# A change to a kernel

A Trainium2 kernel in raw Bass. Each change is traced through the code before it is run; then its result is given, and at the end why.

## The inputs

From the reference program:

~~~python
kernel_name = 'mk_adaln_d1_jaxref_r4_bde05e'
_drawn_inputs = setup_inputs
def setup_inputs(seed: int=0):
    np.random.seed(seed)
    _w = jnp.asarray
    def _L0_attn_setup():
        import jax, jax.numpy as jnp
        import numpy as np
        ROPE_THETA = 10000.0
        def _apply_rope(x, theta=ROPE_THETA):
            L, d_k = (x.shape[-2], x.shape[-1])
            inv_freq = 1.0 / theta ** (jnp.arange(0, d_k, 2, dtype=jnp.float32) / d_k)
            ang = jnp.arange(L, dtype=jnp.float32)[:, None] * inv_freq[None, :]
            ang = jnp.repeat(ang, 2, axis=-1)
            xr = x.reshape(x.shape[:-1] + (d_k // 2, 2))
            rot = jnp.stack((-xr[..., 1], xr[..., 0]), axis=-1).reshape(x.shape)
            return x * jnp.cos(ang) + rot * jnp.sin(ang)
        key = jax.random.key(seed)
        k1, k2, k3 = jax.random.split(key, 3)
        B, L, D = (2, 512, 512)
        std_qkv = np.sqrt(2.0 / (D + 3 * D)).astype(np.float32)
        std_o = np.sqrt(2.0 / (D + D)).astype(np.float32)
        return {'x': jax.random.normal(k1, (B, L, D), dtype=jnp.float32), 'W_qkv': jax.random.normal(k2, (3 * D, D), dtype=jnp.float32) * std_qkv, 'W_o': jax.random.normal(k3, (D, D), dtype=jnp.float32) * std_o}
    _L0_attn_in = _L0_attn_setup()
    def _L0_ffn_setup():
        import jax, jax.numpy as jnp
        import numpy as np
        TOP_K = 2
        key = jax.random.key(seed)
        k0, k1, k2, k3 = jax.random.split(key, 4)
        B, S, D, E, H = (4, 256, 512, 16, 256)
        x = jax.random.normal(k0, (B, S, D), jnp.float32) * 0.02
        Wg = jax.random.normal(k1, (E, D), jnp.float32) * 0.02
        balance_bias = jnp.zeros((E,), jnp.float32)
        W1 = jax.random.normal(k2, (E, D, H), jnp.float32) * 0.02
        W2 = jax.random.normal(k3, (E, H, D), jnp.float32) * 0.02
        return {'x': x, 'Wg': Wg, 'balance_bias': balance_bias, 'W1': W1, 'W2': W2}
    _L0_ffn_in = _L0_ffn_setup()
    _L0_c = _w((lambda *s: np.random.randn(*s).astype(np.float32) * 0.05)(4, 512))
    _L0_wmod = _w((lambda *s: np.random.randn(*s).astype(np.float32) * 0.05)(512, 6 * 512) * 512 ** (-0.5))
    _d = {'L0_attn_x': _L0_attn_in['x'], 'L0_attn_W_qkv': _L0_attn_in['W_qkv'], 'L0_attn_W_o': _L0_attn_in['W_o'], 'L0_ffn_Wg': _L0_ffn_in['Wg'], 'L0_ffn_balance_bias': _L0_ffn_in['balance_bias'], 'L0_ffn_W1': _L0_ffn_in['W1'], 'L0_ffn_W2': _L0_ffn_in['W2'], 'L0_c': _L0_c, 'L0_wmod': _L0_wmod}
    _x0 = _d['L0_attn_x']
    _d['L0_attn_x'] = jax.random.normal(jax.random.fold_in(jax.random.key(seed), 1), (4, 1024, 512), dtype=_x0.dtype)
    del _x0
    return _d
def setup_inputs(seed=0):
    import zlib
    import numpy as np
    out = dict(_drawn_inputs(seed))
    spreads = {'L0_ffn_balance_bias': (0.0, 0.8)}
    factors = {'L0_attn_W_qkv': 3.076,
     'L0_attn_W_o': 2.773,
     'L0_ffn_Wg': 4.448,
     'L0_ffn_W1': 4.239,
     'L0_ffn_W2': 4.152}
    for name, (base, spread) in spreads.items():
        noise = np.random.default_rng([zlib.crc32(name.encode()), seed]).standard_normal(out[name].shape)
        drawn = base * np.exp(spread * noise) if base else spread * noise
        out[name] = jnp.asarray(drawn.astype(out[name].dtype))
    for name, factor in factors.items():
        out[name] = (out[name] * factor).astype(out[name].dtype)
    return out
~~~

## The kernel

This version passes the check below. Parts that the changes do not touch are left out, as marked.

~~~python
import concourse.bass as bass
from concourse import mybir
from contextlib import ExitStack
B, L, D, H = 4, 1024, 512, 16
DH = D // H
E, F = 16, 256
P = 128
NT = L // P
TT = B * NT
C = D // P
HG = 4
G = H // HG
QC = 512
NQC = L // QC
EPS = 1e-5
SCALE = 1.0 / float(DH) ** 0.5
MROW = 3 * DH
STEPS = 24
GROUPS = B * G
BANKS = 7
PROBS = 4
PRIMED = 1
def project_step(i, t):
    return STEPS * (i - 1) + 3 * t - 13
def norm_step(b, t):
    return project_step(G * b, t) - 4
# ... lines 27 to 35 left out
PROJECT = {project_step(i, t): (i, t) for i in range(GROUPS) for t in range(NT)}
TURN = {step + 2: it for step, it in PROJECT.items()}
NORM_A = {norm_step(b, t): (b, t) for b in range(B) for t in range(NT)}
# ... lines 39 to 46 left out
SECOND = {second_step(b, t): (b, t) for b in range(B) for t in range(NT)}
SECOND_STAT = {step + 1: bt for step, bt in SECOND.items()}
SECOND_H = {step + 2: bt for step, bt in SECOND.items()}
SECOND_T = {step + 3: bt for step, bt in SECOND.items()}
SECOND_L = {step + 4: bt for step, bt in SECOND.items()}
# ... lines 52 to 63 stand in the diff
    i, n = divmod(step, STEPS)
    return sum(SUMS[n % 2::2]) * i + sum(SUMS[n % 2:n + 1:2])
# ... lines 66 to 69 left out
    if step in SCORE:
# ... lines 71 to 73 left out
        if step in table:
            major, minor = table[step]
            uses.append((kind, (2 if kind in ("max_turn", "den") else NT) * major + minor))
    if step in SCORE:
        uses.append(("max", NM * SCORE[step][0] + SCORE[step][1] + 1))
    if step in PROJECT:
# ... lines 80 to 83 left out
    handed, bank, before = [-1] * BANKS, {}, {}
    for k, use in enumerate(RING):
# ... lines 86 to 91 left out
        before[use] = handed[bank[use]]
        handed[bank[use]] = k
    return bank, before
BANK, BEFORE = place_uses()
SLOTS = -(-(2 * B * L + E * (P - 1)) // P)
assert SLOTS % 4 == 0
SA, CA, GA, SB, CB, GB = range(6)
MB_S, MB_C = 0, 1
def adaln_block(nc, x, w_qkv_t, w_o_t, wg_t, bal, w1, w2, c_t, w_mod, ident, masks, rope, k_ones,
                counts, tok_ids, earlier_t, out):
    f32, f32r, bf16 = mybir.dt.float32, mybir.dt.float32r, mybir.dt.bfloat16
    i32, u32 = mybir.dt.int32, mybir.dt.uint32
    ALU, ACT, AX = mybir.AluOpType, mybir.ActivationFunctionType, mybir.AxisListType
    ds = bass.ds
    mod_dram = nc.dram_tensor("mod_dram", [6, B, D], f32, kind="Internal").ap()
    w_dram = nc.dram_tensor("w_dram", [2, G, P, C, 384], f32, kind="Internal").ap()
# ... lines 108 to 111 left out
    with ctx:
        def sem(name):
            return ctx.enter_context(nc.semaphore(name))
# ... lines 115 to 120 left out
        ident_f = keep("ident_f", [P, P])
        logits = keep("logits", [P, TT, E])
        with ExitStack() as part:
            def sb(name, shape, dt=f32):
                return part.enter_context(nc.sbuf_tensor(name, shape, dt))
            w_parts = sb("w_parts", [P, 2, 2, C, 384], f32r)
            h_hi = sb("h_hi", [P, C, L], f32r)
            h_lo = sb("h_lo", [P, C, L], f32r)
            stack_t = sb("stack_t", [P, 2, 2, HG, L], f32r)
            parts = sb("parts", [P, 4, 2 * P], f32r)
            v_tok = sb("v_tok", [P, 2, NT, HG, DH])
            probs = sb("probs", [P, PROBS, 2, QC])
            prob_sum = sb("prob_sum", [P, 2, 2, QC])
            ones = sb("ones", [P, DH])
            y_t = sb("y_t", [P, G, L])
            w_out = sb("w_out", [P, G, D])
            w_gate = sb("w_gate", [P, C, E])
            trig = sb("trig", [P, 2, 2, NT, DH])
            masks_b = sb("masks_b", [P, 2, P], bf16)
            ident_b = sb("ident_b", [P, P], bf16)
# ... lines 141 to 147 stand in the diff
            h2 = sb("h2", [P, D])
            h2_t = sb("h2_t", [P, C, P])
            rope_a = sb("rope_a", [P, 2, 2 * P])
# ... lines 151 to 159 left out
            max_tok = sb("max_tok", [P, NT // 2, MROW + 2 * HG])
            c_sb = sb("c_sb", [P, C, B])
            c_exp = sb("c_exp", [P, C, B])
# ... lines 163 to 282 stand in the diff
                sem("stat_step"), sem("rstd_step"), sem("rstd_pow"), sem("rstd_ready"))
            stat_ready, x_hat_ready, h_scaled = sem("stat_ready"), sem("x_hat_ready"), sem("h_scaled")
            ht_ps, ht_hi, ht_lo = sem("ht_ps"), sem("ht_hi"), sem("ht_lo")
            qkv_ps, rope_terms, v_ready, roped = sem("qkv_ps"), sem("rope_terms"), sem("v_ready"), sem("roped")
# ... lines 287 to 301 left out
            x1_out, h2_out = sem("x1_out"), sem("h2_out")
            PIECES = 6
            stack_dram = nc.dram_tensor("stack_dram", [GROUPS * G, P, 4, 2 * P], f32, kind="Internal").ap()
            with nc.Block() as block:
# ... lines 306 to 316 stand in the diff
                    def load_x(b, t):
                        u = b * NT + t
# ... lines 319 to 337 stand in the diff
                                .then_inc(mod2_in, 16)
# ... lines 339 to 346 left out
                    def parts_to_dram(i, j):
                        sp.wait_ge(parts_lo, NT * i + 2 * j + 2)
                        sp.dma_start(stack_dram[G * i + j, :, :, :], parts[:, :, :].bitcast(f32)).then_inc(stack_out, 16)
                    def stack_parts(i, j):
# ... lines 351 to 356 stand in the diff
                        for k, pieces in enumerate(((0, 2), (1, 2), (0, 3))):
                            for s, piece in enumerate(pieces):
# ... lines 359 to 367 stand in the diff
                            load_x(*LOAD_X[step])
                        if step in LOAD_W:
                            load_w(LOAD_W[step])
# ... lines 371 to 387 left out
                def _(pe):
# ... lines 389 to 413 left out
                    def first_norm(b, t):
# ... lines 415 to 417 left out
                        for c in range(C):
                            mm = nc.tensor.transpose(ring[:, BANK[use], c * P:c * P + P],
                                                     x_hat[:, c * P:c * P + P], ident_f[:, :])
                        mm.then_inc(ht_ps, 1)
                    def project(i, t):
# ... lines 423 to 435 stand in the diff
                        mm.then_inc(qkv_ps, 1)
# ... lines 437 to 444 left out
                    def score_rows(i, m):
# ... lines 446 to 448 left out
                        diagonal = kc == qt // 4
# ... lines 450 to 455 stand in the diff
                                              stack_t[0:MROW, i % 2, 1, h, kc * 512:kc * 512 + width],
# ... lines 457 to 488 left out
                    def values(step):
# ... lines 490 to 494 left out
                            pe.wait_ge(v_ready, NT * (i + 1))
# ... lines 496 to 501 stand in the diff
                                                  start=first, stop=last)
                        mm.then_inc(pv_done, 1)
# ... lines 504 to 531 left out
                    def gate_logits(b, t):
# ... lines 533 to 535 left out
                        for c in range(C):
# ... lines 537 to 543 stand in the diff
                            score_rows(SCORE[step][0], SCORE[step][1])
# ... lines 545 to 565 left out
                def _(act):
                    def exponentials(step):
# ... lines 568 to 573 stand in the diff
                        bank = BANK["columns", 2 * step]
                        nc.scalar.activation(probs[:, step % PROBS, :, q0:QC], ring[:, bank:bank + 2, q0:QC], ACT.Exp)\
                            .then_inc(exp_ready, 1)
                    def normalise(b, t):
# ... lines 578 to 580 left out
                        act.wait_ge(rstd_ready, u + 1)
                        nc.scalar.activation(x_hat[:, :], x_in[:, u % 2, :], ACT.Identity, bias=rstd[:, u % 2, 2:3],
                                             scale=rstd[:, u % 2, 1:2]).then_inc(x_hat_ready, 1)
# ... lines 584 to 595 stand in the diff
                        act.wait_ge(h_scaled, C * (u + 1))
                        nc.scalar.copy(h_hi[:, :, t * P:t * P + P], turned).then_inc(ht_hi, 1)
# ... lines 598 to 604 left out
                    def high_parts(i, t):
# ... lines 606 to 611 left out
                        nc.scalar.copy(parts[:, 0:4:2, cols],
                                       ring[:, BANK[use], 0:2 * P].rearrange("p (s n) -> p s n", s=2)).then_inc(parts_hi, 1)
# ... lines 614 to 619 stand in the diff
                        nc.scalar.copy(stack_t[MROW:MROW + 2 * HG, i % 2, 0, :, half * QC:half * QC + QC],
                                       row.unsqueeze(1).to_broadcast([2 * HG, HG, QC])).then_inc(max_in, 1)
                    def take_output(i, qc):
# ... lines 623 to 628 stand in the diff
                        act.wait_ge(den_ps, 2 * i + qc + 1)
                        den = ring[:, BANK[use], :]
                        nc.scalar.activation(den, den, ACT.Ln).then_inc(den_log, 1)
                    def reciprocal(i, qc):
                        use = ("den", 2 * i + qc)
                        act.wait_ge(den_log, 2 * i + qc + 1)
                        den = ring[:, BANK[use], :]
                        nc.scalar.activation(den, den, ACT.Exp, scale=-1.0).then_inc(den_exp, 1)
# ... lines 637 to 643 left out
                    def take_logits(b, t):
# ... lines 645 to 656 stand in the diff
                            high_parts(*TURN[step])
# ... lines 658 to 671 left out
                def _(dve):
# ... lines 673 to 783 left out
                    def second_normalise(b, t):
# ... lines 785 to 791 left out
                        nc.vector.scalar_tensor_tensor(out=h2[:, :], in0=x1[:, u % 2, :],
                                                       scalar=mean_var2[:, u % 2, 0:1], in1=mod_b[:, MB_C, :],
                                                       op0=ALU.subtract, op1=ALU.mult).then_inc(x_hat2, 1)
                        dve.wait_ge(rstd2_ready, u + 1)
                        dve.wait_ge(x_hat2, u + 1)
# ... lines 797 to 803 stand in the diff
                            maximum(SCORE[step][0], SCORE[step][1])
# ... lines 805 to 825 left out
                def _(pool):
# ... lines 827 to 847 left out
                    def sum_probs(step):
# ... lines 849 to 863 left out
                        nc.gpsimd.tensor_tensor(total[:, :, q0:QC], then[:, :, q0:QC], now[:, :, q0:QC], ALU.add)\
                            .then_inc(summed[0], 1)
# ... lines 866 to 873 stand in the diff
                    def rope_sum(i, t):
                        u = NT * i + t
# ... lines 876 to 884 stand in the diff
                            gate_out_weights(*GATE_OUT[step])
                        if 0 <= step < STEPS * GROUPS and SUMS[step % STEPS] and step % 2 == 0:
# ... lines 887 to 890 left out
        with ExitStack() as part:
            def sb(name, shape, dt=f32):
                return part.enter_context(nc.sbuf_tensor(name, shape, dt))
# ... lines 894 to 907 left out
            with ExitStack() as inner:
# ... lines 909 to 943 left out
                tok_ps = inner.enter_context(nc.psum_tensor("tok_ps", [P, SLOTS], f32))
                with nc.Block() as block:
                    @block.sync
                    def _(sp):
                        sp.dma_start(bal_b[:, :], bal.to_broadcast([P, E])).then_inc(tab_in, 16)
                        sp.dma_start(count[:, :], counts).then_inc(tab_in, 16)
                        sp.dma_start(ids[:, :], tok_ids).then_inc(tab_in, 16)
                        sp.dma_start(earlier[:, :], earlier_t).then_inc(tab_in, 16)
                        for b in range(B):
                            sp.dma_start(gb_b[:, b, :], mod_dram[GB, b:b + 1, :].to_broadcast([P, D]))\
                                .then_inc(gb_in, 16)
                        sp.wait_ge(gb_in, 16 * B)
                    @block.scalar
                    def _(act):
                        act.wait_ge(tab_in, 64)
                        act.dma_start(w1_sb[:, :, :, :], w1).then_inc(w_in[0], 16)
                        act.dma_start(w2_sb[:, :, :, :], w2).then_inc(w_in[1], 16)
                        act.wait_ge(r_dve, 1)
                        nc.scalar.activation(score[:, :, :], z[:, :, :], ACT.Exp, scale=-1.0).then_inc(r_act, 1)
# ... lines 963 to 979 left out
                    def _(pool):
                        nc.gpsimd.memset(all_ones[:, :], 1.0).then_inc(filled, 1)
                        nc.gpsimd.memset(restart[:, :, :], 1.0).then_inc(filled, 1)
                        pool.wait_ge(pos_ready, 1)
                        pool.wait_ge(tab_in, 64)
                        for t in range(TT):
                            if t >= 4:
                                pool.wait_ge(ids_ps, t - 3)
                            nc.gpsimd.tensor_scalar(sel_row[:, t % 4, 1, :], count[:, :], row_f[:, t, 1:2], None,
                                                    ALU.is_equal)\
                                .then_inc(row_selected, 1)
# ... lines 991 to 1215 left out
                    def _(sp):
                        for t in range(EARLY):
                            if t % 2 == 0:
                                sp.wait_ge(y_read, PRIMED + 4 * (t // 2 + 1))
                            sp.dma_start(x_early[:, t, :], x1_dram[t, :, :]).then_inc(early_in, 16)
                        sp.wait_ge(early_in, 16 * EARLY)
# ... lines 1222 to 1231 left out
                def _(sp):
                    for t in range(TT):
                        k = t % DEPTH
                        if t >= DEPTH:
                            sp.wait_ge(out_s[k], 16 * (t // DEPTH))
                        sp.dma_start(y_pair[:, k, :, :],
                                     y_dram[2 * P * t:2 * P * t + 2 * P, :].rearrange("(p n) d -> p n d", n=2)).then_inc(y_in[k], 16)
                        if t >= EARLY:
                            sp.dma_start(x_late[:, t - EARLY, :], x1_dram[t, :, :]).then_inc(late_in[k], 16)
                @block.scalar
                def _(act):
                    for t in range(TT + 2):
                        if t < TT:
                            k = t % DEPTH
                            act.wait_ge(y_in[k], 16 * (t // DEPTH + 1))
                            nc.scalar.activation(y_pair[:, k, 1, :], y_pair[:, k, 1, :], ACT.Copy, scale=weight[:, t, 1:2])\
                                .then_inc(m_b, 1)
                        if t >= 2:
                            u = t - 2
                            act.wait_ge(m_x, u + 1)
                            act.dma_start(out_tiles[u, :, :], y_pair[:, u % DEPTH, 0, :]).then_inc(out_s[u % DEPTH], 16)
                    for k in range(DEPTH):
                        act.wait_ge(out_s[k], 16 * (TT // DEPTH))
                @block.vector
                def _(dve):
                    for t in range(TT):
                        k = t % DEPTH
                        y = y_pair[:, k, 0, :]
                        dve.wait_ge(m_b, t + 1)
                        nc.vector.scalar_tensor_tensor(out=y, in0=y, scalar=weight[:, t, 0:1], in1=y_pair[:, k, 1, :],
                                                       op0=ALU.mult, op1=ALU.add).then_inc(m_w, 1)
                        dve.wait_ge(m_w, t + 1)
                        nc.vector.tensor_tensor(y, y, gb_b[:, t // NT, :], ALU.mult).then_inc(m_g, 1)
                        dve.wait_ge(m_g, t + 1)
                        if t >= EARLY:
                            dve.wait_ge(late_in[k], 16 * ((t - EARLY) // DEPTH + 1))
                        x_at = x_early[:, t, :] if t < EARLY else x_late[:, t - EARLY, :]
                        nc.vector.tensor_tensor(y, y, x_at, ALU.add).then_inc(m_x, 1)
def _constants(np):
    ident = np.eye(P, dtype=np.float32)
    later = np.triu(np.ones((P, P), np.float32), 1) * np.float32(-1e30)
    masks = np.ascontiguousarray(np.stack([later, later.T], 1))
# ... lines 1274 to 1276 left out
    rope = np.stack([np.concatenate([cos, cos], 1), np.concatenate([-sin, sin], 1)])
    rope = rope.astype(np.float32).reshape(2, 1, NT, P, DH) * np.array([SCALE, 1.0], np.float32).reshape(1, 2, 1, 1, 1)
    rope = np.ascontiguousarray(rope.transpose(3, 0, 1, 2, 4))
    k_ones = np.zeros((P, HG), np.float32)
# ... lines 1281 to 1286 left out
    earlier = np.triu(np.ones((P, P), np.float32), 1)
    return dict(ident=ident, masks=masks, rope=rope, k_ones=k_ones, counts=rows(P),
                tok_ids=tok_ids, earlier_t=earlier)
# ... lines 1290 to 1296 left out
        w_qkv_t=chunks(w.T), w_o_t=chunks(i["L0_attn_W_o"].T), wg_t=chunks(i["L0_ffn_Wg"].T),
# ... lines 1298 to 1300 left out
        c_t=chunks(i["L0_c"].T), w_mod=chunks(i["L0_wmod"].reshape(D, 6, D)))
# ... lines 1302 to 1315 left out
~~~

## The check

Each version is built for the chip and then run in the instruction-level simulator with its race detector on. The run must end, and the outputs must be finite and agree with the reference within bounds. A version can fail by a data race, a semaphore race, a deadlock, NaN or inf, wrong values, a read of memory that it has not written, or a refusal by the build. The simulator fills memory that was never written with NaN and refuses most reads of bytes that still belong to an earlier tile.

## Change 1, to the kernel above

~~~diff
--- before.py
+++ after.py
@@ -52,12 +52,18 @@
 STACK_OUT = {step: (i, t // 2) for step, (i, t) in TURN.items() if t % 2}
 STACK_IN = {step + 1: ij for step, ij in STACK_OUT.items()}
 LOAD_X = {step - 2: bt for step, bt in NORM_A.items()}
-LOAD_W = {project_step(i, 0) - (10 if i else 5): i for i in range(GROUPS)}
-LOAD_MOD1 = {norm_step(b, 0) - 4: b for b in range(B)}
+LOAD_W = {project_step(i, 0) - 10: i for i in range(2, GROUPS)}
 LOAD_MOD2 = {STEPS * (G * b + G - 1): b for b in range(B)}
 GATE_OUT = {step + 8 + n: (b, n) for step, b in LOAD_MOD2.items() for n in range(2)}
 LOAD_RES = {step - 2: bt for step, bt in SECOND.items()}
-FIRST_STEP, LAST_STEP = min(LOAD_MOD1), max(SECOND_L)
+FIRST_STEP, LAST_STEP = min(LOAD_X), max(SECOND_L)
+MOD_COL = norm_step(0, 0) + 1
+SPLIT = {MOD_COL: 0, -33: 1, -29: 2, -24: 3}
+SPLIT_OUT = {-32: 0, -27: 1, -23: 2, -17: 3}
+MOD_LOAD = {-36: 2, -35: 3, -26: 4, -20: 5}
+MOD_ROW = {-30: 2, -25: 3, -19: 4, -13: 5}
+MOD_OUT = {step + 2: k for step, k in MOD_ROW.items()}
+FIXED = {-35 + 3 * n: (0, n) for n in range(1 + HG)} | {-9 + 3 * n: (1, n) for n in range(1 + HG)}
 TIMELINE = range(FIRST_STEP, LAST_STEP + 1)
 SUMS = [0 if kt == 0 else 2 if kt == 1 and qc == 0 else 1 for qc, kt, hp in PAIRS]
 def sums_upto(step):
@@ -141,7 +147,7 @@
             k_ones_sb = sb("k_ones_sb", [P, HG])
             neg_half = sb("neg_half", [P, 1])
             mod_b = sb("mod_b", [P, 2, D])
-            mod_col = sb("mod_col", [P, 2, 2, C])
+            mod_col = sb("mod_col", [P, 2, C, B])
             x_in = sb("x_in", [P, 2, D])
             x_hat = sb("x_hat", [P, D])
             x1 = sb("x1", [P, 2, D])
@@ -163,120 +169,29 @@
             c_den = sb("c_den", [P, C, B])
             ring = part.enter_context(nc.psum_tensor("ring", [P, BANKS, 512], f32))
             y_ps = part.enter_context(nc.psum_tensor("y_ps", [P, QC], f32))
-            raw_w = y_t[:, :, :].rearrange("p g l -> p (g l)")[:, 0:2 * 1536].rearrange("p (c n) -> p c n", c=2)
-            w_hi_stage = w_parts[:, :, :, :, :].rearrange("p a k c n -> p (a k c n)")\
-                .rearrange("p (c n) -> p c n", c=C)
-            w_lo_stage = [buf[:, :, :].rearrange("p c l -> p (c l)")[:, 0:2 * 1536].rearrange("p (c n) -> p c n", c=2)
-                          for buf in (h_hi, h_lo)]
-            raw_mod = [probs[:, 0:2, :, :].rearrange("p a b q -> p (a b) q"),
-                       prob_sum[:, :, :, :].rearrange("p a b q -> p (a b) q")]
-            mod_row = [x_in[0:B, 0, :], x_in[0:B, 1, :], x1[0:B, 0, :], x_hat[0:B, :], x1[0:B, 1, :], h2[0:B, :]]
-            mod_sign, mod_size = y_t[0:B, G - 1, QC:L], h2_t[0:B, :, :].rearrange("p c n -> p (c n)")
-            masks_f = rope_a[:, 0, :].rearrange("p (k n) -> p k n", k=2)
-            const_in = sem("const_in")
-            raw_w_in, w_split_hi, w_split = sem("raw_w_in"), sem("w_split_hi"), sem("w_split")
+            flat = lambda ap: ap.rearrange("p a b -> p (a b)")
+            by_chunk = lambda ap: ap.rearrange("p (c n) -> p c n", c=C)
+            y_flat, probs_flat = flat(y_t[:, :, :]), flat(probs[:, :, :, :].rearrange("p a b q -> p a (b q)"))
+            stage = [flat(stack_t[:, 1, s, :, :]) for s in range(2)]
+            raw_w = [by_chunk(ap) for ap in (y_flat[:, 0:1536], y_flat[:, 1536:3072], probs_flat[:, 2048:3584],
+                                             flat(w_out[:, :, :])[:, 0:1536])]
+            w_hi = [w_parts[:, 0, 0, :, :], w_parts[:, 1, 0, :, :], by_chunk(stage[0][:, 0:1536]),
+                    by_chunk(stage[1][:, 0:1536])]
+            w_lo = [w_parts[:, 0, 1, :, :], w_parts[:, 1, 1, :, :], by_chunk(stage[0][:, 1536:3072]),
+                    by_chunk(stage[1][:, 1536:3072])]
+            raw_mod = [by_chunk(probs_flat[:, 0:2048]),
+                       by_chunk(flat(prob_sum[:, :, :, :].rearrange("p a b q -> p a (b q)")))]
+            mod_row = {GA: x1[0:B, 0, :], SB: x1[0:B, 1, :], CB: flat(h2_t[0:B, :, :]), GB: y_t[0:B, G - 1, 0:QC]}
+            mod_sign, mod_size = mod_b[0:B, 1, :], h2[0:B, :]
+            masks_f = mod_b[:, 0, 0:2 * P].rearrange("p (k n) -> p k n", k=2)
+            c_in, ident_in, const_in = sem("c_in"), sem("ident_in"), sem("const_in")
+            raw_w_in = [sem(f"raw_w_in{g}") for g in range(G)]
+            w_split_hi, w_split, w_split_out = sem("w_split_hi"), sem("w_split"), sem("w_split_out")
             raw_mod_in = [sem("raw_mod_in0"), sem("raw_mod_in1")]
-            const_ready, w_lo_out, w_hi_out = sem("const_ready"), sem("w_lo_out"), sem("w_hi_out")
+            masks_ready, fixed_rows = sem("masks_ready"), sem("fixed_rows")
             silu_step, mod_ps, mod_step, mod_ready, mod_out = (
                 sem("silu_step"), sem("mod_ps"), sem("mod_step"), sem("mod_ready"), sem("mod_out"))
-            with nc.Block() as block:
-                @block.sync
-                def _(sp):
-                    for k, (dst, src) in enumerate([(ident_f[:, :], ident), (masks_f[:, :, :], masks),
-                                                    (trig[:, :, :, :, :], rope), (k_ones_sb[:, :], k_ones),
-                                                    (w_out[:, :, :], w_o_t), (w_gate[:, :, :], wg_t),
-                                                    (c_sb[:, :, :], c_t)]):
-                        sp.dma_start(dst, src).then_inc(const_in, 16)
-                    for k in range(6):
-                        if k >= 2:
-                            sp.wait_ge(mod_ps, k - 1)
-                        sp.dma_start(raw_mod[k % 2], w_mod[:, :, k, :]).then_inc(raw_mod_in[k % 2], 16)
-                    for k in range(6):
-                        sp.wait_ge(mod_ready, k + 1)
-                        sp.dma_start(mod_dram[k, :, :], mod_row[k]).then_inc(mod_out, 16)
-                    sp.wait_ge(mod_out, 96)
-                @block.gpsimd
-                def _(pool):
-                    nc.gpsimd.memset(neg_half[:, :], -0.5).then_inc(const_ready, 1)
-                    nc.gpsimd.memset(ones[:, :], 1.0).then_inc(const_ready, 1)
-                    for half in range(2):
-                        if half:
-                            pool.wait_ge(w_split, 1)
-                        pool.dma_start(raw_w, w_qkv_t[:, 2 * half:2 * half + 2, :]).then_inc(raw_w_in, 16)
-                        pool.wait_ge(w_split_hi, half + 1)
-                        nc.gpsimd.tensor_tensor(w_lo_stage[half], raw_w,
-                                                w_hi_stage[:, 2 * half:2 * half + 2, :].bitcast(f32),
-                                                ALU.subtract).then_inc(w_split, 1)
-                @block.scalar
-                def _(act):
-                    nc.scalar.preload_act_table_set("natural_log_exp_and_others")
-                    act.wait_ge(const_in, 112)
-                    nc.scalar.activation(c_exp[:, :, :], c_sb[:, :, :], ACT.Exp, scale=-1.0).then_inc(silu_step, 1)
-                    for half in range(2):
-                        act.wait_ge(raw_w_in, 16 * (half + 1))
-                        nc.scalar.copy(w_hi_stage[:, 2 * half:2 * half + 2, :], raw_w).then_inc(w_split_hi, 1)
-                    act.wait_ge(w_split, 2)
-                    for half in range(2):
-                        for g in range(G):
-                            act.dma_start(w_dram[1, g, :, 2 * half:2 * half + 2, :],
-                                          w_lo_stage[half][:, :, 384 * g:384 * g + 384].bitcast(f32)).then_inc(w_lo_out, 16)
-                    for g in range(G):
-                        act.dma_start(w_dram[0, g, :, :, :],
-                                      w_hi_stage[:, :, 384 * g:384 * g + 384].bitcast(f32)).then_inc(w_hi_out, 16)
-                @block.vector
-                def _(dve):
-                    nc.vector.memset(max_tok[:, :, :], 0.0).then_inc(const_ready, 1)
-                    for parity in range(2):
-                        nc.vector.memset(stack_t[MROW:P, parity, 0, :, :].bitcast(u32), 0).then_inc(const_ready, 1)
-                    dve.wait_ge(const_in, 112)
-                    nc.vector.tensor_copy(masks_b[:, :, :], masks_f[:, :, :]).then_inc(const_ready, 1)
-                    nc.vector.tensor_copy(ident_b[:, :], ident_f[:, :]).then_inc(const_ready, 1)
-                    dve.wait_ge(silu_step, 1)
-                    nc.vector.tensor_scalar_add(c_den[:, :, :], c_exp[:, :, :], 1.0).then_inc(silu_step, 1)
-                    dve.wait_ge(silu_step, 2)
-                    nc.vector.reciprocal(c_exp[:, :, :], c_den[:, :, :]).then_inc(silu_step, 1)
-                    dve.wait_ge(silu_step, 3)
-                    nc.vector.tensor_tensor(c_den[:, :, :], c_exp[:, :, :], c_sb[:, :, :], ALU.mult)\
-                        .then_inc(silu_step, 1)
-                    for h in range(HG):
-                        for parity in range(2):
-                            nc.vector.tensor_copy(stack_t[MROW:P, parity, 1, h, :],
-                                                  k_ones_sb[MROW:P, h:h + 1].to_broadcast([P - MROW, L]))\
-                                .then_inc(const_ready, 1)
-                    step = 0
-                    for k in range(6):
-                        dve.wait_ge(mod_ps, k + 1)
-                        row, ps = mod_row[k], ring[0:B, k % 2, :]
-                        if k in (CA, CB):
-                            nc.vector.tensor_scalar_add(row, ps, 1.0).then_inc(mod_ready, 1)
-                        elif k in (SA, SB):
-                            nc.vector.tensor_copy(row, ps).then_inc(mod_ready, 1)
-                        else:
-                            if step:
-                                dve.wait_ge(mod_ready, k)
-                            sign, size = mod_sign, mod_size
-                            nc.vector.tensor_scalar(sign, ps, 0.0, 2.0, ALU.is_ge, ALU.mult).then_inc(mod_step, 1)
-                            nc.vector.tensor_scalar(size, ps, -1.0, None, ALU.mult).then_inc(mod_step, 1)
-                            step += 2
-                            dve.wait_ge(mod_step, step)
-                            nc.vector.scalar_tensor_tensor(out=size, in0=size, scalar=0.25, in1=ps,
-                                                           op0=ALU.max, op1=ALU.max).then_inc(mod_step, 1)
-                            step += 1
-                            dve.wait_ge(mod_step, step)
-                            nc.vector.scalar_tensor_tensor(out=row, in0=sign, scalar=-1.0, in1=size,
-                                                           op0=ALU.add, op1=ALU.mult).then_inc(mod_ready, 1)
-                @block.tensor
-                def _(pe):
-                    pe.wait_ge(silu_step, 4)
-                    for k in range(6):
-                        pe.wait_ge(raw_mod_in[k % 2], 16 * (k // 2 + 1))
-                        if k >= 2:
-                            pe.wait_ge(mod_ready, k - 1)
-                        for c in range(C):
-                            mm = nc.tensor.matmul(ring[0:B, k % 2, :], c_den[:, c, :], raw_mod[k % 2][:, c, :],
-                                                  start=(c == 0), stop=(c == C - 1))
-                        mm.then_inc(mod_ps, 1)
-            mod1_in, mod2_in = sem("mod1_in"), sem("mod2_in")
+            mod2_in = sem("mod2_in")
             w_parts_in = [sem("w_parts_in0"), sem("w_parts_in1")]
             x_in_s = [sem("x_in0"), sem("x_in1")]
             stat_step, rstd_step, rstd_pow, rstd_ready = (
@@ -306,11 +221,9 @@
                 @block.sync
                 def _(sp):
                     def load_w(i):
-                        if i == 0:
-                            sp.wait_ge(w_lo_out, 16 * 2 * G)
-                            sp.wait_ge(w_hi_out, 16 * G)
-                        if i >= 2:
-                            sp.wait_ge(qkv_ps, NT * (i - 1))
+                        if i == 2:
+                            sp.wait_ge(w_split_out, 16 * 2 * G)
+                        sp.wait_ge(qkv_ps, NT * (i - 1))
                         for k in range(2):
                             sp.dma_start(w_parts[:, i % 2, k, :, :].bitcast(f32), w_dram[k, i % G, :, :, :])\
                                 .then_inc(w_parts_in[i % 2], 16)
@@ -319,19 +232,15 @@
                         if u >= 2:
                             sp.wait_ge(x_hat_ready, u - 1)
                         sp.dma_start(x_in[:, u % 2, :], x_tiles[u, :, :]).then_inc(x_in_s[u % 2], 16)
-                    def load_mod1(b):
-                        if b >= 2:
-                            sp.wait_ge(h_scaled, C * NT * (b - 1))
-                        for k in (SA, CA):
-                            sp.dma_start(mod_col[:, b % 2, k, :], mod_dram[k, b, :].rearrange("(c p) -> p c", p=P),
-                                         allow_slow_non_contiguous=True)\
-                                .then_inc(mod1_in, 16)
                     def load_mod2(b):
                         if b:
                             sp.wait_ge(h2_ready, b * NT)
                             sp.wait_ge(o_ps, b * NT)
                             sp.wait_ge(x1_out, 16 * b * NT)
-                            sp.dma_start(w_out[:, :, :], w_o_t).then_inc(w_out_in, 16)
+                        else:
+                            sp.wait_ge(mod_out, 64)
+                            sp.wait_ge(w_split, G)
+                        sp.dma_start(w_out[:, :, :], w_o_t).then_inc(w_out_in, 16)
                         sp.dma_start(x1[:, 1, :], mod_dram[GA, b:b + 1, :].to_broadcast([P, D])).then_inc(gate_in, 16)
                         for k, row in ((MB_S, SB), (MB_C, CB)):
                             sp.dma_start(mod_b[:, k, :], mod_dram[row, b:b + 1, :].to_broadcast([P, D]))\
@@ -351,6 +260,8 @@
                         sp.wait_ge(stack_out, 16 * (G * i + j + 1))
                         if i >= 2:
                             sp.wait_ge(st_ps, STEPS * (i - 2) + (12 + 4 * j if j < 2 else STEPS))
+                        if i == 1 and j == 0:
+                            sp.wait_ge(w_split_out, 16 * 2 * G)
                         if G * i + j >= 2:
                             sp.wait_ge(stack_in[j % 2], 16 * PIECES * (2 * i + j // 2))
                         cols = slice(2 * P * j, 2 * P * j + 2 * P)
@@ -359,9 +270,26 @@
                                 sp.dma_start(stack_t[DH * k:DH * k + DH, i % 2, s, :, cols].bitcast(f32),
                                              stack_dram[G * i + j, :, piece, :].rearrange("(h d) n -> d h n", d=DH))\
                                     .then_inc(stack_in[j % 2], 16)
+                    def load_mod(k):
+                        if k >= 2:
+                            sp.wait_ge(mod_ps, k - 1)
+                        sp.dma_start(raw_mod[k % 2], w_mod[:, :, k, :]).then_inc(raw_mod_in[k % 2], 16)
+                    def mod_row_out(k):
+                        sp.wait_ge(mod_ready, k + 1)
+                        sp.dma_start(mod_dram[k, :, :], mod_row[k]).then_inc(mod_out, 16)
+                    sp.dma_start(c_sb[:, :, :], c_t).then_inc(c_in, 16)
+                    load_mod(SA)
+                    sp.dma_start(ident_f[:, :], ident).then_inc(ident_in, 16)
+                    load_mod(CA)
                     for step in TIMELINE:
-                        if step in LOAD_MOD1:
-                            load_mod1(LOAD_MOD1[step])
+                        if step == FIRST_STEP + 1:
+                            for dst, src in ((trig[:, :, :, :, :], rope), (masks_f, masks), (k_ones_sb[:, :], k_ones),
+                                             (w_gate[:, :, :], wg_t)):
+                                sp.dma_start(dst, src).then_inc(const_in, 16)
+                        if step in MOD_LOAD:
+                            load_mod(MOD_LOAD[step])
+                        if step in MOD_OUT:
+                            mod_row_out(MOD_OUT[step])
                         if step in LOAD_MOD2:
                             load_mod2(LOAD_MOD2[step])
                         if step in LOAD_X:
@@ -423,13 +351,15 @@
                         use = ("project", NT * i + t)
                         if i % G == 0:
                             pe.wait_ge(ht_lo, i // G * NT + t + 1)
-                        if t == 0:
-                            pe.wait_ge(w_parts_in[i % 2], 32 * (i // 2 + 1))
+                        if t == 0 and i < 2:
+                            pe.wait_ge(w_split, i + 1)
+                        elif t == 0:
+                            pe.wait_ge(w_parts_in[i % 2], 32 * (i // 2))
                         bank_free(use)
-                        w_hi, w_lo = w_parts[:, i % 2, 0, :, :], w_parts[:, i % 2, 1, :, :]
+                        hi, lo = w_parts[:, i % 2, 0, :, :], w_parts[:, i % 2, 1, :, :]
                         cols = slice(t * P, t * P + P)
                         products = [(lhs, rhs, c) for c in range(C)
-                                    for lhs, rhs in ((h_hi, w_hi), (h_hi, w_lo), (h_lo, w_hi))]
+                                    for lhs, rhs in ((h_hi, hi), (h_hi, lo), (h_lo, hi))]
                         for k, (lhs, rhs, c) in enumerate(products):
                             mm = nc.tensor.matmul(ring[:, BANK[use], 0:384], lhs[:, c, cols], rhs[:, c, :],
                                                   start=(k == 0), stop=(k == len(products) - 1))
@@ -450,6 +380,8 @@
                         if qt % 2 == 0 and h == 0 and kc == 0:
                             j = qt // 2
                             pe.wait_ge(stack_in[j % 2], 16 * PIECES * (2 * i + j // 2 + 1))
+                        if i == 0 and m == 0:
+                            pe.wait_ge(masks_ready, 2)
                         bank_free(use)
                         mm = nc.tensor.matmul(ring[:, BANK[use], 0:width],
                                               stack_t[0:MROW, i % 2, 0, h, qt * P:qt * P + P],
@@ -496,6 +428,8 @@
                         pe.wait_ge(exp_ready, step + 1)
                         if first and (i or qc):
                             pe.wait_ge(y_ready, 2 * i + qc)
+                        elif n == 1:
+                            pe.wait_ge(mod_ready, 6)
                         for h in range(HG):
                             mm = nc.tensor.matmul(y_ps[DH * h:DH * h + DH, q0:QC], v_tok[:, i % 2, kt, h, :],
                                                   probs[:, (step - 1 + h // 2) % PROBS, h % 2, q0:QC],
@@ -537,7 +471,30 @@
                             mm = nc.tensor.matmul(ring[:, BANK[use], 0:E], h2_t[:, c, :], w_gate[:, c, :],
                                                   start=(c == 0), stop=(c == C - 1))
                         mm.then_inc(logit_ps, 1)
+                    def modulation_columns(k):
+                        if k == 0:
+                            pe.wait_ge(silu_step, 4)
+                        pe.wait_ge(raw_mod_in[k], 16)
+                        for d in range(C):
+                            for c in range(C):
+                                at = (C * k + d) * B
+                                mm = nc.tensor.matmul(y_ps[:, at:at + B], raw_mod[k][:, c, d * P:d * P + P], c_den[:, c, :],
+                                                      start=(c == 0), stop=(c == C - 1))
+                        mm.then_inc(mod_ps, 1)
+                    def modulation_row(k):
+                        pe.wait_ge(raw_mod_in[k % 2], 16 * (k // 2 + 1))
+                        pe.wait_ge(mod_ready, k)
+                        for c in range(C):
+                            mm = nc.tensor.matmul(y_ps[0:B, :], c_den[:, c, :], raw_mod[k % 2][:, c, :],
+                                                  start=(c == 0), stop=(c == C - 1))
+                        mm.then_inc(mod_ps, 1)
+                    pe.wait_ge(ident_in, 16)
                     for step in TIMELINE:
+                        if step == MOD_COL:
+                            modulation_columns(SA)
+                            modulation_columns(CA)
+                        if step in MOD_ROW:
+                            modulation_row(MOD_ROW[step])
                         if 0 <= step < STEPS * GROUPS:
                             score_columns(step)
                         if step in SCORE:
@@ -568,6 +525,9 @@
                         qc, kt, hp = PAIRS[step % STEPS]
                         q0 = max(0, kt * P - qc * QC)
                         act.wait_ge(st_ps, step + 1)
+                        if step == 0:
+                            act.wait_ge(mod_ps, 6)
+                            act.wait_ge(w_split, G)
                         if step >= PROBS:
                             act.wait_ge(pv_done, (step - PROBS) // 2 + 1)
                             act.wait_ge(summed[step % 2], sums_reading(step - PROBS))
@@ -584,12 +544,12 @@
                     def first_norm(b, t):
                         u = b * NT + t
                         turned = ring[:, BANK["norm", u], :].rearrange("p (c n) -> p c n", c=C)
-                        if t == 0:
-                            act.wait_ge(mod1_in, 32 * (b + 1))
+                        if u == 0:
+                            act.wait_ge(mod_ready, 2)
                         act.wait_ge(ht_ps, u + 1)
                         for c in range(C):
                             nc.scalar.activation(turned[:, c, :], turned[:, c, :], ACT.Identity,
-                                                 bias=mod_col[:, b % 2, SA, c:c + 1], scale=mod_col[:, b % 2, CA, c:c + 1])\
+                                                 bias=mod_col[:, SA, c, b:b + 1], scale=mod_col[:, CA, c, b:b + 1])\
                                 .then_inc(h_scaled, 1)
                         if b:
                             act.wait_ge(qkv_ps, NT * (G * b - 1) + t + 1)
@@ -614,6 +574,8 @@
                     def rows_of_max(i, half):
                         use = ("max_turn", 2 * i + half)
                         act.wait_ge(max_ps, 2 * i + half + 1)
+                        if i < 2 and half == 0:
+                            act.wait_ge(fixed_rows, (1 + HG) * (i + 1))
                         if i >= 2:
                             act.wait_ge(st_ps, STEPS * (i - 1))
                         row = ring[MROW:MROW + 2 * HG, BANK[use], :]
@@ -623,6 +585,8 @@
                         act.wait_ge(pv_done, STEPS // 2 * i + (NT // 2 if qc == 0 else STEPS // 2))
                         if i >= G:
                             act.wait_ge(o_ps, (i // G - 1) * NT + (qc + 1) * (NT // 2))
+                        if i == G - 1 and qc == 0:
+                            act.wait_ge(mod_out, 64)
                         nc.scalar.copy(y_t[:, i % G, qc * QC:qc * QC + QC], y_ps[:, :]).then_inc(y_ready, 1)
                     def logarithm(i, qc):
                         use = ("den", 2 * i + qc)
@@ -645,12 +609,25 @@
                         use = ("logits", b * NT + t)
                         act.wait_ge(logit_ps, b * NT + t + 1)
                         nc.scalar.copy(logits[:, b * NT + t, :], ring[:, BANK[use], 0:E]).then_inc(logit_ready, 1)
-                    act.wait_ge(w_lo_out, 16 * 2 * G)
+                    def load_raw_w(g):
+                        act.dma_start(raw_w[g], w_qkv_t[:, :, 384 * g:384 * g + 384]).then_inc(raw_w_in[g], 16)
+                    def high_weights(g):
+                        act.wait_ge(raw_w_in[g], 16)
+                        nc.scalar.copy(w_hi[g], raw_w[g]).then_inc(w_split_hi, 1)
+                    load_raw_w(0)
+                    nc.scalar.preload_act_table_set("natural_log_exp_and_others")
+                    act.wait_ge(c_in, 16)
+                    nc.scalar.activation(c_exp[:, :, :], c_sb[:, :, :], ACT.Exp, scale=-1.0).then_inc(silu_step, 1)
                     for step in TIMELINE:
                         if 0 <= step < STEPS * GROUPS:
                             exponentials(step)
                         if step in NORM_B:
                             normalise(*NORM_B[step])
+                        if step in SPLIT:
+                            high_weights(SPLIT[step])
+                        if step == MOD_COL:
+                            for g in range(1, G):
+                                load_raw_w(g)
                         if step in NORM_C:
                             first_norm(*NORM_C[step])
                         if step in TURN:
@@ -797,7 +774,56 @@
                         nc.vector.scalar_tensor_tensor(out=h2[:, :], in0=h2[:, :],
                                                        scalar=rstd2[:, u % 2, 1:2], in1=mod_b[:, MB_S, :],
                                                        op0=ALU.mult, op1=ALU.add).then_inc(h2_ready, 1)
+                    def low_weights(g):
+                        dve.wait_ge(w_split_hi, g + 1)
+                        nc.vector.tensor_tensor(w_lo[g], raw_w[g], w_hi[g].bitcast(f32), ALU.subtract).then_inc(w_split, 1)
+                    def modulation_columns(k):
+                        dve.wait_ge(mod_ps, k + 1)
+                        ps = y_ps[:, C * B * k:C * B * k + C * B].rearrange("p (c b) -> p c b", b=B)
+                        if k == CA:
+                            nc.vector.tensor_scalar_add(mod_col[:, k, :, :], ps, 1.0).then_inc(mod_ready, 1)
+                        else:
+                            nc.vector.tensor_copy(mod_col[:, k, :, :], ps).then_inc(mod_ready, 1)
+                    def modulation_row(k):
+                        dve.wait_ge(mod_ps, k + 1)
+                        row, ps = mod_row[k], y_ps[0:B, :]
+                        if k == CB:
+                            nc.vector.tensor_scalar_add(row, ps, 1.0).then_inc(mod_ready, 1)
+                        elif k == SB:
+                            nc.vector.tensor_copy(row, ps).then_inc(mod_ready, 1)
+                        else:
+                            step = 0 if k == GA else 3
+                            if k == GB:
+                                dve.wait_ge(mod_ready, k)
+                            sign, size = mod_sign, mod_size
+                            nc.vector.tensor_scalar(sign, ps, 0.0, 2.0, ALU.is_ge, ALU.mult).then_inc(mod_step, 1)
+                            nc.vector.tensor_scalar(size, ps, -1.0, None, ALU.mult).then_inc(mod_step, 1)
+                            dve.wait_ge(mod_step, step + 2)
+                            nc.vector.scalar_tensor_tensor(out=size, in0=size, scalar=0.25, in1=ps,
+                                                           op0=ALU.max, op1=ALU.max).then_inc(mod_step, 1)
+                            dve.wait_ge(mod_step, step + 3)
+                            nc.vector.scalar_tensor_tensor(out=row, in0=sign, scalar=-1.0, in1=size,
+                                                           op0=ALU.add, op1=ALU.mult).then_inc(mod_ready, 1)
+                    nc.vector.memset(max_tok[:, :, :], 0.0)
+                    dve.wait_ge(silu_step, 1)
+                    nc.vector.tensor_scalar_add(c_den[:, :, :], c_exp[:, :, :], 1.0).then_inc(silu_step, 1)
+                    dve.wait_ge(silu_step, 2)
+                    nc.vector.reciprocal(c_exp[:, :, :], c_den[:, :, :]).then_inc(silu_step, 1)
+                    dve.wait_ge(silu_step, 3)
+                    nc.vector.tensor_tensor(c_den[:, :, :], c_exp[:, :, :], c_sb[:, :, :], ALU.mult)\
+                        .then_inc(silu_step, 1)
                     for step in TIMELINE:
+                        if step == MOD_COL:
+                            modulation_columns(SA)
+                            modulation_columns(CA)
+                        if step in SPLIT:
+                            low_weights(SPLIT[step])
+                        if step == MOD_COL + 2:
+                            dve.wait_ge(const_in, 64)
+                            nc.vector.tensor_copy(masks_b[:, :, :], masks_f).then_inc(masks_ready, 1)
+                            nc.vector.tensor_copy(ident_b[:, :], ident_f[:, :]).then_inc(masks_ready, 1)
+                        if step in MOD_ROW:
+                            modulation_row(MOD_ROW[step])
                         if 0 <= step - 1 < STEPS * GROUPS and SUMS[(step - 1) % STEPS] and step % 2 == 0:
                             sum_probs(step - 1)
                         if step in SCORE:
@@ -866,8 +892,7 @@
                     def gate_out_weights(b, n):
                         if n == 0:
                             pool.wait_ge(gate_in, 16 * (b + 1))
-                            if b:
-                                pool.wait_ge(w_out_in, 16 * b)
+                            pool.wait_ge(w_out_in, 16 * (b + 1))
                         part = w_out[:, 2 * n:2 * n + 2, :]
                         nc.gpsimd.tensor_tensor(part, part, x1[:, 1:2, :].to_broadcast([P, 2, D]), ALU.mult)\
                             .then_inc(w_out_gated, 1)
@@ -876,9 +901,29 @@
                         pool.wait_ge(rope_terms, 3 * (u + 1))
                         nc.gpsimd.tensor_tensor(rope_a[:, t % 2, :], rope_a[:, t % 2, :], rope_b[:, :], ALU.add)\
                             .then_inc(roped, 1)
+                    def weights_out(g):
+                        pool.wait_ge(w_split, g + 1)
+                        for k, split in enumerate((w_hi, w_lo)):
+                            pool.dma_start(w_dram[k, g, :, :, :], split[g].bitcast(f32)).then_inc(w_split_out, 16)
+                    def fix_rows(parity, n):
+                        if (parity, n) == (1, 0):
+                            pool.wait_ge(w_split_out, 16 * 2 * G)
+                        if n == 0:
+                            nc.gpsimd.memset(stack_t[MROW:P, parity, 0, :, :].bitcast(u32), 0).then_inc(fixed_rows, 1)
+                        else:
+                            pool.wait_ge(const_in, 64)
+                            nc.gpsimd.tensor_copy(stack_t[MROW:P, parity, 1, n - 1, :],
+                                                  k_ones_sb[MROW:P, n - 1:n].to_broadcast([P - MROW, L]))\
+                                .then_inc(fixed_rows, 1)
+                    nc.gpsimd.memset(neg_half[:, :], -0.5)
+                    nc.gpsimd.memset(ones[:, :], 1.0)
                     for step in TIMELINE:
                         if step in NORM_A:
                             first_deviation(*NORM_A[step])
+                        if step in SPLIT_OUT:
+                            weights_out(SPLIT_OUT[step])
+                        if step in FIXED:
+                            fix_rows(*FIXED[step])
                         if step in SECOND_STAT:
                             second_deviation(*SECOND_STAT[step])
                         if step in GATE_OUT:
~~~

### Trace

1. The diff in order.
 - Tables: `LOAD_W` starts at i=2, `LOAD_MOD1` goes, and `MOD_COL`, `SPLIT`, `SPLIT_OUT`, `MOD_LOAD`, `MOD_ROW`, `MOD_OUT`, `FIXED` arrive.
 - `mod_col` becomes [P,2,C,B]. The whole setup Block goes; scratch aliases and semaphores are new.
 - SP: `load_w`, `load_mod2`, `stack_parts`, `load_mod`, `mod_row_out`, a prologue.
 - PE: `project`, `score_rows` and `values` waits; modulation into `y_ps`.
 - ACT: `exponentials`, `first_norm`, `rows_of_max` and `take_output` waits; weight high parts.
 - DVE: low parts, modulation reads of `y_ps`, mask copies.
 - Pool: `weights_out`, `fix_rows`, memsets, `w_out_in` wait.

2. Steps by hand. `project_step(0,0)` = -37 and `norm_step(0,0)` = -41, so `FIRST_STEP` = -43 and `MOD_COL` = -40. `SPLIT` falls at -40, -33, -29, -24. `MOD_LOAD` is at -36, -35, -26, -20, `MOD_ROW` at -30, -25, -19, -13, `MOD_OUT` at -28, -23, -17, -11. `FIXED` runs -35..-23 for parity 0 and -9..3 for parity 1. `load_w(2)` is at step 1. Every key lies inside the timeline.

3. Weights. `w_hi[0]` and `w_lo[0]` are `w_parts[:,0,0]` and `[:,0,1]`, the layout that `project` reads. `project(0,0)` waits `w_split` 1, `project(1,0)` waits 2, and both splits are queued earlier. Does `load_w(2)` overwrite parity 0 too soon? It waits `w_split_out` 128, which is 4 groups times 2 DMAs times 16, and `qkv_ps` 8. `project(2,0)` then waits 32*(2//2) = 32, from two DMAs. Both the `w_dram` write and its read are covered.

4. Staging in `stack_t` parity 1: 3072 of 4096 words per half. `stack_parts(1,0)` and `fix_rows(1,0)` both wait `w_split_out` 128. `rows_of_max` waits `fixed_rows` 5 or 10, equal to the memset plus four copies per parity, all from Pool. SP writes rows 0..95 and Pool rows 96..127, so the bytes are disjoint.

5. Raw buffers. `raw_w[0:2]` use `y_flat` 0..3071, the GB row uses 3072..3583, `raw_w[2]` uses `probs_flat` 2048..3583 beside `raw_mod[0]` at 0..2047. No overlap. The first write of `probs` waits `mod_ps` 6 and `w_split` 4; the same ACT waits precede the first `y_t` write. `take_output(3,0)` waits `mod_out` 64 before covering the GB row. `raw_w[3]` is `w_out`, reloaded after `w_split` 4.

6. Rows and `mod_dram`. Rows GA, SB, CB, GB give 4*16 = 64 on `mod_out`, which `load_mod2(0)` awaits before reading `mod_dram` and overwriting `x1[:,1]` and `mod_b`. `masks_f` lies in `mod_b[:,0,0:256]`, read before `MOD_ROW` on DVE, while `mod_sign` is `mod_b[0:B,1]`. `mod_step` totals 3 after GA, and GB starts from 3. SA and CA are no longer stored; printed readers use GA, SB, CB and GB only.

7. Is `ident_f` read by DVE (`ident_b`) without a wait on `ident_in`? DVE waits only `const_in` 64, and the Trainium skill's DMA page says that DMAs of one queue are not ordered by it. However, PE executes `pe.wait_ge(ident_in, 16)` before any `mod_ps` increment, and DVE has waited `mod_ps` at -40 before the copy at -38. The chain closes it. `trig` and `k_ones_sb` sit behind `const_in` 64 on DVE and Pool respectively.

8. The memsets without increments. `max_tok` is cleared on DVE ahead of the silu instructions, whose increments DVE itself awaits. `ones` precedes later Pool increments that feed PE. `neg_half` is read in left-out deviation lines; nothing printed decides that read.

9. Deadlock. `load_mod(2)` at -36 waits `mod_ps` 1, produced by PE at -40 from data in the SP prologue. `load_mod(5)` at -20 waits `mod_ps` 4, from PE at -25. `exponentials(0)` waits `mod_ps` 6, from -13. PE `modulation_row(k)` waits `mod_ready` k, one DVE read earlier. No cycle appears. `raw_mod_in[0]` is awaited at 16, 32, 48, each load issued only after the preceding wait has been passed.

10. Modulation values. Columns land at `(C*k + d)*B`, so SA occupies `y_ps` columns 0..15 and CA 16..31; DVE rearranges as (c b), matching `mod_col`. Each d group finishes its four c products before the next opens, so the start flags do no harm to the sums. Operand shapes [128,128] by [128,4] are legal.

11. Now the bank. `y_ps` is [P,512] fp32, exactly one 2 KiB bank. On PE the calls are consecutive: `modulation_columns(SA)` ends with `mm.then_inc(mod_ps, 1)`, then `modulation_columns(CA)` waits only `pe.wait_ge(raw_mod_in[k], 16)` with k=1 and writes `y_ps[:, 16:20]` onward, all partitions. On DVE `dve.wait_ge(mod_ps, 1)` releases `tensor_copy(mod_col[:, 0], y_ps[:, 0:16])`. Does anything order that copy against the CA matmuls? PE's first wait on `mod_ready` is in `modulation_row(2)`, at value 2, ten steps later. `raw_mod_in[1]` comes from a load that waits for nothing from DVE, since `load_mod(CA)` has k < 2. No line orders the two.

12. Are disjoint columns enough? The Trainium skill's PSUM page says that a TensorE write and a VectorE access to one bank and quadrant collide even at disjoint columns, and that the hardware does not arbitrate. All four quadrants are shared here. The rows path waits `mod_ready` k before each reuse of the bank, and `values` waits `mod_ready` 6; only the SA to CA pair has no such wait. The removed block alternated two ring banks, so its next matmul could run beside a read only in another bank.

13. Could arrival times hide it? CA's data is a later 1 MiB load, so DVE may finish first on some schedules; but PE may also reach SA late, through `silu_step` 4, with CA's data already in. Order therefore rests on timing alone.

14. Weighing: weights, aliases, rows, identity and waits close. The remaining finding is an unordered PE write and DVE read in `y_ps`'s bank. It is met early, at step -40, and the forecast is a PSUM bank conflict reported as a race. The doubt is whether the detector counts disjoint columns, or actual overlap only.

Verdict before the run: it fails with a data race (chance of passing: 40 in 100).

### Result

The version failed with a data race.

~~~text
PsumBankConflict: PSUM bank conflict (core 0): DVE READ(y_ps) and the earlier PE WRITE(y_ps) both use PSUM bank 7, partitions 0-31, and nothing orders them: the earlier instruction is PE instruction #25 and engine DVE is only synchronized with PE instructions through #16.
Prior Instruction I-1159 :  PE Matmult out=[dt.float32@y_ps_set+24:[[512, 128], [1, 4]]] in=[dt.float32@c_den_set:[[16, 128], [1, 4]], dt.float32@prob_sum_set+256:[[2048, 128], [1, 128]]] start_tensor_calc=True stop_tensor_calc=False tile_size=(128, 128) tile_position=(0, 0) 
Current Instruction I-12923 : DVE TensorCopy wait:S[mod_ps]>=1 out=[dt.float32@mod_col_set:[[32, 128], [1, 16]]] in=[dt.float32@y_ps_set:[[512, 128], [1, 16]]]  update:S[mod_ready]++1
~~~

## Trying a fix

Step 11 found it: DVE's `mod_ps>=1` covers PE through #16, the last SA matmul; #25 is CA's d=2, c=0 matmul, writing `y_ps` column 24 of bank 7. The shared column reads must await count 2; PE's row matmuls already await both copies.

~~~diff
--- before.py
+++ after.py
@@ -779,5 +779,5 @@
                         nc.vector.tensor_tensor(w_lo[g], raw_w[g], w_hi[g].bitcast(f32), ALU.subtract).then_inc(w_split, 1)
                     def modulation_columns(k):
-                        dve.wait_ge(mod_ps, k + 1)
+                        dve.wait_ge(mod_ps, 2)
                         ps = y_ps[:, C * B * k:C * B * k + C * B].rearrange("p (c b) -> p c b", b=B)
                         if k == CA:
~~~

Count 2 on `mod_ps` comes with CA's last matmul, so both copies follow all 32 column matmuls, and `modulation_row(2)` waits `mod_ready` 2 before writing the bank again. No cycle arises: CA needs only `silu_step` 4 and a prologue load. The remaining risk is a later fault hidden until now, such as the unsignalled `neg_half` memset on Pool or a reuse of staging bytes at left-out lines. Chance of passing: 77 in 100.

The patched version failed with a data race.

~~~text
RaceCondition: Serialization hazard (Pool instruction with Q7 core 6 writing SBUF partitions 96-111 then Pool instruction with Q7 core 0 writing SBUF partitions 96-111): the earlier instruction is Pool instruction #17 and engine Pool is only synchronized with Pool instructions through #16 when the current instruction issues; two Q7 cores both reading, or both writing, the same 16 SBUF partitions at the same time can corrupt data and hang the Pool engine (seen on trn2 hardware). Make the Pool engine wait for the earlier instruction's completion before it issues the current one.
Earlier instruction:
[cut]
~~~

### A second try, on top of the first

The `y_ps` conflict is gone; a second fault it hid now shows. The message, whose instruction listing is cut, says Pool #17 writes partitions 96-111 with Q7 core 6, then a Pool instruction writes them with core 0, while Pool has awaited only #16. Cores count from the operand's start partition. The change moved the fixed rows to Pool: `fix_rows` starts at `MROW` = 96, so core 0 takes 96-111, where a partition-0 operand gives them to core 6. #17 is likely a full-height instruction at a left-out line. Waits would be needed before and after every `fix_rows` call; moving its memsets and copies to VectorE, where the old block had them, removes both directions at once and leaves steps and counts unchanged.

~~~diff
--- before.py
+++ after.py
@@ -805,4 +805,14 @@
                             nc.vector.scalar_tensor_tensor(out=row, in0=sign, scalar=-1.0, in1=size,
                                                            op0=ALU.add, op1=ALU.mult).then_inc(mod_ready, 1)
+                    def fix_rows(parity, n):
+                        if (parity, n) == (1, 0):
+                            dve.wait_ge(w_split_out, 16 * 2 * G)
+                        if n == 0:
+                            nc.vector.memset(stack_t[MROW:P, parity, 0, :, :].bitcast(u32), 0).then_inc(fixed_rows, 1)
+                        else:
+                            dve.wait_ge(const_in, 64)
+                            nc.vector.tensor_copy(stack_t[MROW:P, parity, 1, n - 1, :],
+                                                  k_ones_sb[MROW:P, n - 1:n].to_broadcast([P - MROW, L]))\
+                                .then_inc(fixed_rows, 1)
                     nc.vector.memset(max_tok[:, :, :], 0.0)
                     dve.wait_ge(silu_step, 1)
@@ -825,4 +835,6 @@
                         if step in MOD_ROW:
                             modulation_row(MOD_ROW[step])
+                        if step in FIXED:
+                            fix_rows(*FIXED[step])
                         if 0 <= step - 1 < STEPS * GROUPS and SUMS[(step - 1) % STEPS] and step % 2 == 0:
                             sum_probs(step - 1)
@@ -906,14 +918,4 @@
                         for k, split in enumerate((w_hi, w_lo)):
                             pool.dma_start(w_dram[k, g, :, :, :], split[g].bitcast(f32)).then_inc(w_split_out, 16)
-                    def fix_rows(parity, n):
-                        if (parity, n) == (1, 0):
-                            pool.wait_ge(w_split_out, 16 * 2 * G)
-                        if n == 0:
-                            nc.gpsimd.memset(stack_t[MROW:P, parity, 0, :, :].bitcast(u32), 0).then_inc(fixed_rows, 1)
-                        else:
-                            pool.wait_ge(const_in, 64)
-                            nc.gpsimd.tensor_copy(stack_t[MROW:P, parity, 1, n - 1, :],
-                                                  k_ones_sb[MROW:P, n - 1:n].to_broadcast([P - MROW, L]))\
-                                .then_inc(fixed_rows, 1)
                     nc.gpsimd.memset(neg_half[:, :], -0.5)
                     nc.gpsimd.memset(ones[:, :], 1.0)
@@ -923,6 +925,4 @@
                         if step in SPLIT_OUT:
                             weights_out(SPLIT_OUT[step])
-                        if step in FIXED:
-                            fix_rows(*FIXED[step])
                         if step in SECOND_STAT:
                             second_deviation(*SECOND_STAT[step])
~~~

No printed Pool compute operand of this block starts above partition 0 any more, so the core shift goes. `fixed_rows` still reaches 5 and 10, now from DVE. Its new wait for `w_split_out` 128 at step -9 rests on Pool's DMAs issued by -17, which need only `w_split` 4 from -24, so no cycle appears. The risk left is another hidden fault or a left-out reader of the fixed rows; the odds are favourable. Chance of passing: 80 in 100.

The patched version passed the check.

The pass confirms the two patches together: both `y_ps` copies now follow CA's last matmul, and the fixed rows no longer shift Pool's core mapping. The patched version was not run on a chip. It cures both faults; it gives up the SA copy's overlap with CA's matmuls, and the change's move of the fixed-row fills to Pool. That #17 sits at a left-out line was a guess.

## Why change 1 failed

First fault: the message and the Trainium skill's PSUM page give the rule, that two engines must not use one bank and quadrant unordered, disjoint columns included. The removed block alternated two ring banks, and its PE waited `mod_ready` k-1 before it reused a bank. The page measured such overlaps raising `PSUM_COLLISION` on trn2, with colliding reads mostly returning wrong data, so a run on the chip would go wrong whenever the two overlap in time.

Second fault: the second message gives the rule, that Pool must await an earlier Pool instruction before a different Q7 core does the same kind of access, a read after a read or a write after a write, on the same 16 partitions. The core follows from the operand's start partition, so a fill of `stack_t[MROW:P]` and an operand from partition 0 reach the same rows through different cores. Before the change VectorE filled these rows, and Pool's two setup memsets and its split subtractions all started at partition 0. A `stack_t` fill beside an unrelated Pool write that starts at partition 0 and reaches those rows shares no bytes with it and still needs that order.

The trace in hindsight. The forecast of a bank conflict was right. Step 11 decided it, by running the two consecutive PE calls against the first DVE wait; step 12 supplied the disjoint-column rule. The first result settles the doubt in step 14: the checker counts the bank, not overlapping columns.

The trace missed a second fault, which the first one hid. Step 4 compared the bytes that SP and Pool write, and counted `fixed_rows`, but did not ask which Q7 cores a Pool operand starting at partition 96 uses beside Pool's other operands. Step 14 was therefore wrong to count the rows and waits as closed.

Step 2 holds on recount: "`project_step(0,0)` = -37" is 24*(-1) - 13, and "`FIXED` runs -35..-23 for parity 0 and -9..3 for parity 1" is right. Step 10's column ranges hold too.

Step 8 rested on left-out lines for `neg_half`; the patched version keeps that memset without an increment and passed.

To carry over. When a change lets successive matmul groups share a PSUM bank and quadrant that another engine reads, check that the reader's wait covers the last group written before the writer next waits for the reader; a wait for the first group's count does not, even at disjoint columns. When it moves work to Pool, compare start partitions with the neighbouring Pool instructions as well: disjoint bytes do not keep two Q7 cores from both reading, or both writing, the same 16 partitions.
